# A change to a kernel

A Trainium2 kernel in raw Bass for eight cores. Each change is traced through the code before it is run; then its result is given, and at the end why.

## The inputs

From the reference program:

~~~python
kernel_name = 'mk_decoder_postln_d2_seqx_r8_70b428'
~~~

The reference program's inputs, by name, type and shape, before any split over the cores:

~~~text
x: float32 [8, 256, 128]
ctx_1024: float32 [8, 512, 128]
L0_attn_Wq: float32 [128, 128]
L0_attn_bq: float32 [128]
L0_attn_Wk: float32 [128, 128]
L0_attn_bk: float32 [128]
L0_attn_Wv: float32 [128, 128]
L0_attn_bv: float32 [128]
L0_attn_Wo: float32 [128, 128]
L0_attn_norm_w: float32 [8]
L0_xattn_Wq: float32 [128, 128]
L0_xattn_bq: float32 [128]
L0_xattn_Wk: float32 [128, 128]
L0_xattn_bk: float32 [128]
L0_xattn_Wv: float32 [128, 128]
L0_xattn_bv: float32 [128]
L0_xattn_Wo: float32 [128, 128]
L0_xattn_bo: float32 [128]
L0_ffn_w1: float32 [512, 128]
L0_ffn_conv_w: float32 [512, 1, 3]
L0_ffn_conv_b: float32 [512]
L0_ffn_w2: float32 [128, 512]
L1_attn_wq: float32 [128, 128]
L1_attn_wk: float32 [128, 128]
L1_attn_wv: float32 [128, 128]
L1_attn_wgq: float32 [128, 64]
L1_attn_wgk: float32 [128, 64]
L1_attn_wgv: float32 [128, 64]
L1_attn_r_out_w: float32 [64, 128]
L1_attn_gate_local_w: float32 [16, 8]
L1_attn_gate_remote_w: float32 [16, 8]
L1_attn_w_out: float32 [128, 128]
L1_xattn_ln_g: float32 [128]
L1_xattn_ln_b: float32 [128]
L1_xattn_cln_g: float32 [128]
L1_xattn_cln_b: float32 [128]
L1_xattn_Wq: float32 [128, 1024]
L1_xattn_Wkv: float32 [128, 128]
L1_xattn_Wo: float32 [1024, 128]
L1_xattn_Wff1: float32 [128, 1024]
L1_xattn_Wff2: float32 [512, 128]
L1_ffn_up: float32 [8, 256, 128]
L1_ffn_gate: float32 [8, 256, 128]
L1_ffn_down: float32 [8, 128, 256]
L1_ffn_router: float32 [8, 128]
L1_ffn_w_up_s: float32 [256, 128]
L1_ffn_w_gate_s: float32 [256, 128]
L1_ffn_w_down_s: float32 [128, 256]
~~~

## The kernel

This version passes the check below. Parts that the changes do not touch are left out, as marked.

~~~python
from contextlib import ExitStack
import numpy as np
import concourse.bass as bass
from concourse import mybir
F32 = mybir.dt.float32
F16 = mybir.dt.float16
BF16 = mybir.dt.bfloat16
ALU = mybir.AluOpType
ACT = mybir.ActivationFunctionType
AX = mybir.AxisListType
NCORES, S, D, SC = 8, 256, 128, 512
P = 128
NT = S // P
NK = SC // P
# ... lines 15 to 22 left out
XH, XD = 16, 64
NP = XH // 2
FFC = HID // P
NE, EH = 8, 256
# ... lines 27 to 34 left out
LAYER = sum(UNITS)
LATENT_BANK = (7, 0)
RING = 6
LAG = (3, 3, 2, 2, 2, 5)
CAUSAL_LAG = (1, 2)
PER_GROUP = (1, 2)
def unit(L, t, i):
    g, kt = (i, 0) if t == 0 else (i // 2, i % 2 if L < 2 else 1 - i % 2)
    return LAYER * L + UNITS[0] * t + i, g, kt, WIN if (L, t, kt) == (2, 1, 0) else P
ON_POOL = (10, 170)
def on_pool(t, i):
# ... lines 46 to 52 stand in the diff
        if on_diagonal(t_, i_):
            causal_made[on_pool(t_, i_)] += 1
            CAUSAL_COUNT[t_, i_] = causal_made[on_pool(t_, i_)]
HEAD_STEP = HG * ROWS + DH
# ... lines 57 to 63 stand in the diff
AT_10 = (0, 1, 2, 3, 4, 4, 5, 5)
AT_11 = (0, 3, 2, 8, 0, 1, 3, 3, 9)
def units_before(L, t):
    return LAYER * L + UNITS[0] * t
def groups_before(L, t):
    return NG * (NT * (L - 1) + t)
def tile(t):
    return slice(t * P, t * P + P)
def spans(columns):
    at, n = {}, 0
    for name, width in columns:
# ... lines 75 to 77 left out
W_LOADS = (
    [("qkv0", 384), ("o0", 128)],
    [("k1", 128), ("v1", 128), ("q1", 128), ("o1", 128), ("cols", 6)],
    [("q2", 128), ("k2", 128), ("v2", 128), ("gq", 64), ("gk", 64), ("gv", 64), ("rout", 128), ("o2", 128)],
    [("xk", 128), ("xv", 64), ("xq", XH * XD), ("xo", XH * XD), ("ff1", 2 * HID), ("ff2", HID)],
    [("router", NE), ("ugs", 2 * EH), ("downs", 2 * D), ("ug", NE * 2 * EH), ("down", 2 * NE * D)],
# ... lines 84 to 89 left out
C_COLS = [("cos", NT * DH), ("sin", NT * DH), ("head", HG), ("one", 1),
          ("latm", NLH), ("idx", NE), ("tri", P)]
C_AT, C_ALL = spans(C_COLS)
def decoder_program(nc, x, ctx, w, w12, rows, convrows, cst, out):
    with ExitStack() as st:
# ... lines 95 to 100 left out
        sig = Signals()
# ... lines 102 to 111 left out
        area = [sb(f"AREA{n}", [P, width]) for n, width in enumerate((4096, 4096, 3072, 3072, 2048))]
# ... lines 113 to 124 left out
        W2Q = sb("W2Q", [P, HID // P, D], BF16)
        TERN = view(0, 5 * HID, [2, HID])
        wsum = sb("wsum", [P, 2])
# ... lines 128 to 131 left out
        ones = sb("ones", [P, P])
# ... lines 133 to 138 left out
        GPROD = sb("GPROD", [P, 2, D])
        def weight(name):
            a, b = W_AT[name]
            return W[:, a:b]
# ... lines 143 to 151 left out
        XIN = sb("XIN", [P, NT, D])
        CTX = sb("CTX", [P, NK, D])
        CN = sb("CN", [P, NK, D])
        X = sb("X", [P, NT, D])
        Y = sb("Y", [P, NT, D])
        XN = sb("XN", [P, NT, D])
        XT = sb("XT", [P, S])
        ZT = sb("ZT", [P, S])
        XNT = sb("XNT", [P, S])
# ... lines 161 to 163 left out
        QK = view(1, 0 * 512, [NT, 2 * D])
        QR = view(1, 1 * 512, [NT, 2 * D])
        SQ = view(1, 2 * 512, [NT, 2 * D])
        QS = view(2, 0, [NT, 2 * D])
        ROT = view(1, 3 * 512, [NT, 2 * D])
# ... lines 169 to 177 left out
        V0 = sb("V0", [P, NT, D])
# ... lines 179 to 203 left out
        VX = sb("VX", [P, NK, XD])
        QHI = view(1, 0, [NP, 2 * S], F16)
        QX = view(1, 2048, [NP, 2 * S], F16)
        NMW = sb("NMW", [P, NP, 4], F16)
        PX = view(0, 0, [2, NK, 512])
        XS = VP[1][:].rearrange("p t n -> p (t n)")[:, 0:1024].rearrange("p (b n) -> p b n", b=2)
        ONE16 = sb("ONE16", [P, 2, XD], F16)
        XR = V0[:].rearrange("p t n -> p (t n)")
        OT = view(2, 0, [NP, S])
        FTH = view(3, 2048, [FFC, S])
        FF = view(2, 2048, [FFC, S])
        OHB = sb("OHB", [P, NT, NE], BF16)
        XM = view(3, 0, [NE, S])
# ... lines 217 to 220 left out
        HME = view(0, 0, [2, NE, S])
        warm_up = sb("warm_up", [P, 1])
        LN_LIFT = sb("LN_LIFT", [P, 1])
        RNDS = sb("RNDS", [P, 2])
        SM = sb("SM", [P, 512])
        PS = st.enter_context(nc.psum_tensor("PS", [P, 8, 512], F32))
        def bank(k, lo=0, n=512):
            return PS[:, k, lo:lo + n]
        def sm(a, n):
            return SM[:, a:a + n]
        STATS, MV, VAR, VAR2, RSTD, RSTD2 = 0, 36, 48, 54, 486, 492
        SSUM, RMS2, QMAX = 64, 128, 416
        AMAX, INV, SCALE, DESCALE = 192, 194, 196, 198
# ... lines 234 to 239 stand in the diff
        FF_BANK = (0, 0, 2, 0)
        QUERIES, KEYS_ = range(2)
        KEY_QUERY, QUERY_KEY0, QUERY_KEY1 = range(3)
        def q_bank(c):
            return 5 if c == 1 else 0
        def value_bank(c):
            return 1 if c == NP - 1 else 5
        def sum_bank(c):
            return 3 if c == NP - 1 else value_bank(c)
        def halves(a, part):
# ... lines 250 to 252 left out
        def _(sp):
# ... lines 254 to 270 left out
            for t in range(NT):
                sp.wait_ge(sig["out"], t + 1)
                sp.dma_start(out[:, t, :], X[:, t, :]).then_inc(sig["stored"], 16)
            sp.wait_ge(sig["stored"], 16 * NT)
        @block.tensor
        def _(pe):
# ... lines 277 to 279 left out
            def single(name):
                done_once[0] += 1
                assert SINGLE_PS[name] == done_once[0]
                return sig["single_ps"], 1
            def nothing():
                pass
            def transpose_tiles(src, k, name, ready, counts):
                for t in range(NT):
                    pe.wait_ge(sig[ready], counts[t])
                    ins = tr(bank(k, t * P, P), src[:, t, :], ident[:])
                ins.then_inc(sig[name], 1)
# ... lines 291 to 299 left out
            def keep_warm(place, k=None):
                n = scored[0]
                if FILL.get(place) and k is None and n >= 2:
                    pe.wait_ge(sig["p"], n - 1)
                for _ in range(FILL.get(place, 0)):
                    mm(bank(4 + n % 2 if k is None else k, 0, P), identb[:], identb[:], start=True, stop=True)
# ... lines 306 to 373 left out
            def square_scales():
# ... lines 375 to 378 left out
                ins.then_inc(*single("rmsT"))
# ... lines 380 to 386 left out
            def attention(L, t, side=(), at=()):
                lag, weighed = LAG[2 * L + t], 0
                for i in range(UNITS[t] + lag):
                    keep_warm((L, t, i))
# ... lines 391 to 400 left out
            def out_project(L, t):
                o, w_ = bank(t, P, P), weight(("o0", "o1", "o2")[L])
# ... lines 403 to 410 left out
            def x_transpose(t, ready, n):
                transpose_tile(X, t, "xT_ps", ready, t + 1)
            def queries1(t):
                pe.wait_ge(sig["xT"], 2 + t + 1)
                mm(bank(t, P, P), weight("q1"), XT[:, tile(t)], start=True, stop=True).then_inc(sig["qc_ps"], 1)
# ... lines 416 to 424 left out
            def to_ffn(t):
                return [nothing, lambda: out_project(1, t), lambda: transpose_tile(Y, t, "xsT_ps", "xs", t + 1)]
# ... lines 427 to 436 left out
            keep_warm("start")
# ... lines 438 to 441 left out
            for t in range(NT):
                keep_warm(("qkv", t))
                pe.wait_ge(sig["xT"], t + 1)
                mm(bank(2 + t, 0, 384), XT[:, tile(t)], weight("qkv0"), start=True, stop=True).then_inc(sig["qkv_ps"], 1)
            transpose_tiles(CTX, 6, "cT_ps", "ctx_in", (16, 16))
            def stacks(t):
                keep_warm(("stacks", t))
                pe.wait_ge(sig["ident"], 2)
                pe.wait_ge(sig["qe" if t == 0 else "qe_pool"], 1)
                for n, e in enumerate((QE, KE)):
# ... lines 452 to 454 left out
            def keys1():
# ... lines 456 to 458 left out
                mm(bank(2, 0, S), weight("k1"), CTXT[:], start=True, stop=True).then_inc(*single("kc"))
            def key_stack(t):
                pe.wait_ge(sig["kc"], 1)
# ... lines 462 to 464 left out
            def values1():
                pe.wait_ge(sig["qkT"], 4)
                for t in range(NT):
                    ins = mm(bank(1, t * P, P), CTXT[:, tile(t)], weight("v1"), start=True, stop=True)
                ins.then_inc(*single("v1"))
            def weight_sums():
                pe.wait_ge(sig["wabs"], 1)
                pe.wait_ge(sig["v1"], 1)
                mm(bank(1, 0, 2), ones[:], wsum[:], start=True, stop=True).then_inc(*single("wsum"))
# ... lines 474 to 483 left out
            keep_warm(("ffn", 1))
# ... lines 485 to 489 left out
            for k in range(NK):
                ins = tr(bank(6, k * P, P), CN[:, k, :], ident[:])
            ins.then_inc(*single("cnT"))
# ... lines 493 to 496 left out
                ins.then_inc(sig["hT_ps"], 1)
            keep_warm(("ffn", 2))
            turn_hidden(0)
            pe.wait_ge(sig["cnT"], 1)
            pe.wait_ge(sig["w_in3"], 16)
            mm(bank(7), weight("xk"), CNT[:], start=True, stop=True).then_inc(*single("xk"))
            turn_hidden(1)
            pe.wait_ge(sig["w2q"], 1)
            for t in range(NT):
                pe.wait_ge(sig["hT"], t + 1)
# ... lines 507 to 512 stand in the diff
            def queries_keys2(t):
                pe.wait_ge(sig["xT"], 4 + t + 1)
                pe.wait_ge(sig["w_in2"], 16)
                mm(bank(t, P, P), weight("q2"), XT[:, tile(t)], start=True, stop=True)
                mm(bank(t, 2 * P, P), weight("k2"), XT[:, tile(t)], start=True, stop=True).then_inc(sig["qc_ps"], 1)
            def query_stack2(t):
                pe.wait_ge(sig["qc"], 2 + t + 1)
                stack(t, QUERIES, t).then_inc(sig["q_ps"], 1)
            def key_stack2(t):
                pe.wait_ge(sig["qc"], 2 + t + 1)
                pe.wait_ge(*((sig["ks2"], 1) if t else (sig["xkv"], 1)))
                stack(6, KEYS_, t).then_inc(sig["k_ps"], 1)
            def values2(t):
                pe.wait_ge(sig["wg"], 1)
                pe.wait_ge(sig["q"], 2 + t + 1)
                mm(bank(t, 0, P), XT[:, tile(t)], weight("v2"), start=True, stop=True)
                for a in range(2):
                    ins = mm(bank(t, P + a * P, P), WGT[:, a, :], XT[:, tile(t)], start=True, stop=True)
                ins.then_inc(sig["v2_ps"], 1)
            def latent_stacks():
                pe.wait_ge(sig["xp"], 1)
                pe.wait_ge(sig["xkl"], 1)
                mm(PS[0:64, 7, 0:S], weight("gq"), XT[:], start=True, stop=True)
                mm(PS[0:64, 7, S:S + NL], weight("gk"), XP[:, 0:NL], start=True, stop=True)
                mm(PS[:, 7, S + NL:S + 2 * NL], XP[:], weight("gv"), start=True, stop=True).then_inc(*single("g"))
# ... lines 538 to 557 left out
            def latent_out():
                pe.wait_ge(sig["remT"], NT)
                mm(bank(LATENT_BANK[1], 0, S), weight("rout")[0:64, :], REMT[:], start=True, stop=True).then_inc(sig["rem2_ps"], 1)
# ... lines 561 to 563 left out
            keep_warm(("window", 0))
# ... lines 565 to 630 left out
            def first_wide_q(t):
                pe.wait_ge(sig["xnT"], t + 1)
                mm(bank(FIRST_Q_BANK[t], t * P, P), weight("xq")[:, 0:P], XNT[:, tile(t)], start=True, stop=True).then_inc(sig["xq0_ps"], 1)
            def wide_q(c):
                if c > 1:
                    pe.wait_ge(sig["ql"], 1 if c == 2 else c)
                mm(bank(q_bank(c), 0, S), weight("xq")[:, c * P:c * P + P], XNT[:], start=True, stop=True).then_inc(sig["xq_ps"], 1)
# ... lines 638 to 648 left out
            def wide_max_pair(c, m):
# ... lines 650 to 652 left out
                for k, keys in enumerate((KHL, KHX)):
                    rows_ = slice(XD * k, XD * k + XD)
# ... lines 655 to 661 left out
            def wide_scores(c, kt):
                n = NK * c + kt
# ... lines 664 to 671 left out
            def wide_weigh(c):
                pe.wait_ge(sig["px"], NK * c + NK)
                if 0 < c < NP - 1:
                    pe.wait_ge(sig["oT"], c)
                for kt in range(NK):
                    for h in range(2):
                        ins = mm(PS[h * XD:(h + 1) * XD, value_bank(c), 0:S], VX[:, kt, :], PX[:, c % 2, kt, h * S:h * S + S],
                                 start=kt == 0, stop=kt == NK - 1, skip_group_check=True)
                ins.then_inc(sig["pvx_ps"], 1)
            def wide_sums(c):
                pe.wait_ge(sig["xsum"], c + 1)
                for part, one in enumerate((ONE16[:, 0].bitcast(BF16), ONE16[:, 1])):
                    for h in range(2):
                        ins = mm(PS[h * XD:(h + 1) * XD, sum_bank(c), S:2 * S], one, halves(XS[:, c % 2], part)[:, h * S:h * S + S],
                                 start=part == 0, stop=part == 1, skip_group_check=True)
                ins.then_inc(sig["den_ps"], 1)
            def wide_out(c):
                pe.wait_ge(sig["oT"], c + 1)
                for t in range(NT):
                    mm(bank(7, t * P, P), OT[:, c, t * P:t * P + P], weight("xo")[:, c * P:c * P + P],
                       start=c == 0 and t == 0, stop=False, skip_group_check=True)
            def wide_ff(i):
                if i == 0:
                    pe.wait_ge(sig["ql"], NP)
                elif i == 2:
                    pe.wait_ge(sig["xmax"], 4 * NP)
# ... lines 698 to 700 left out
                mm(bank(o, 0, S), weight("ff1")[:, i * P:i * P + P], XNT[:], start=True, stop=True)
                mm(bank(o, S, S), weight("ff1")[:, HID + i * P:HID + i * P + P], XNT[:], start=True, stop=True).then_inc(sig["ff_ps"], 1)
            def wide_ff_out(i):
                pe.wait_ge(sig["ff"], i + 1)
                for t in range(NT):
                    ins = mm(bank(7, t * P, P), FF[:, i, t * P:t * P + P], weight("ff2")[:, i * P:i * P + P],
# ... lines 707 to 710 left out
            for n, step in enumerate(to_wide(1)):
                keep_warm(("to_wide", n))
# ... lines 713 to 715 left out
            keep_warm("wide")
# ... lines 717 to 721 left out
            for c in range(NP):
# ... lines 723 to 725 left out
                if c + 1 < NP:
# ... lines 727 to 730 left out
                if c + 2 < NP:
                    wide_q(c + 2)
                else:
                    wide_ff(c + 2 - NP)
                wide_scores(c, 2)
                wide_scores(c, 3)
                if c + 1 < NP:
# ... lines 738 to 744 left out
                if c + 1 < NP:
                    wide_row(c + 1)
                if c >= 2:
                    wide_out(c - 2)
            wide_ff(3)
            wide_sums(NP - 1)
            wide_weigh(NP - 1)
            wide_ff_out(0)
            wide_ff_out(1)
            wide_out(NP - 2)
            wide_ff_out(2)
# ... lines 756 to 779 stand in the diff
                        if i == 0 and part == 0 and e % 2 == 0:
                            pe.wait_ge(sig["xm"], e // 2 + 1)
                        ins = mm(bank(i, part * S, S), weight("ug")[:, e * 512 + c * P:e * 512 + c * P + P], XM[:, e, :],
                                 start=e == 0, stop=e == NE - 1)
                    if i == 0 and part == 0:
                        shared_up(3).then_inc(*single("us"))
                ins.then_inc(sig["ug_ps"], 1)
                if i == 0:
                    pe.wait_ge(sig["hs"], 1)
                    for t in range(NT):
                        for c in range(2):
                            mm(bank(2 + t, 0, P), HS[:, c, t * P:t * P + P], weight("downs")[:, c * D:c * D + D],
                               start=c == 0, stop=False, skip_group_check=True)
            keep_warm("hidden5", 0)
            for c in range(2):
                for t in range(NT):
                    for e in range(NE):
                        pe.wait_ge(sig["hme"], c * NE // 2 + e // 2 + 1)
                        ins = mm(bank(2 + t, 0, P), HME[:, c, e, tile(t)], weight("down")[:, (c * NE + e) * D:(c * NE + e + 1) * D],
                                 start=False, stop=c == 1 and e == NE - 1, skip_group_check=True)
# ... lines 800 to 802 left out
        def _(act):
            f = nc.scalar.activation
            did = Steps("act_step")
            def nothing():
                pass
            def copy_xT(n, t=None):
                act.wait_ge(sig["xT_ps"], n)
                if t is None:
                    f(XT[:], bank(0, 0, S), ACT.Copy).then_inc(*did("xT"))
                else:
                    f(XT[:, tile(t)], bank(t, 0, P), ACT.Copy).then_inc(*did("xT"))
# ... lines 814 to 829 left out
            def copy_queries(k, n, t):
                act.wait_ge(sig["q_ps"], n)
                f(QT[:, :, tile(t)], bank(k).rearrange("p (g n) -> p g n", g=NG), ACT.Copy).then_inc(*did("q"))
# ... lines 833 to 835 left out
            def copy_xsT(t):
                act.wait_ge(sig["xsT_ps"], t + 1)
                f(XST[:, 1 + t * P:1 + t * P + P], bank(t, 0, P), ACT.Copy).then_inc(*did("xsT"))
# ... lines 839 to 844 left out
            def high_queries(t):
                act.wait_ge(sig["roped" if t == 0 else "roped_pool"], 1)
                for n, (e, parts) in enumerate(((KE, slice(0, 2)), (QE, slice(0, 3, 2)))):
                    f(e[:, t].rearrange("p h (a e) -> p h a e", e=DH)[:, :, parts, :],
                      QR[:, t, (1 - n) * D:(2 - n) * D].rearrange("p (h e) -> p h e", e=DH).unsqueeze(2).to_broadcast([P, NH, 2, DH]),
                      ACT.Copy).then_inc(*did("qkhi"))
# ... lines 851 to 853 left out
            def stacks(t):
                act.wait_ge(sig["qkT_ps"], t + 1)
                for n, dst in ((1, K0), (0, Q0)):
                    f(dst[:, :, tile(t)], bank(t).bitcast(F16)[:, n * 512:n * 512 + 512].rearrange("p (g n) -> p g n", g=NG),
                      ACT.Copy).then_inc(*did("qkT"))
            def high_keys():
                act.wait_ge(sig["single_ps"], SINGLE_PS["kc"])
# ... lines 861 to 864 left out
            def square_scales():
                act.wait_ge(sig["single_ps"], SINGLE_PS["rmsT"])
                f(RMST[:], bank(0, 0, S), ACT.Copy).then_inc(*did("rmsT"))
            high_queries(0)
            act.wait_ge(sig["cT_ps"], 1)
            f(CTXT[:], bank(6, 0, S), ACT.Copy).then_inc(*did("cT"))
# ... lines 871 to 881 left out
                f(TH[:, t], bank(2 + t), ACT.Tanh, scale=0.5).then_inc(*did("th"))
            act.wait_ge(sig["hscale"], 1)
            f(U[:, 0, :], U[:, 0, :], ACT.Identity, scale=sm(SCALE, 1), bias=RNDS[:, 0:1]).then_inc(*did("rounded"))
            act.wait_ge(sig["rounded"], 1)
            f(HQ[:, 0, :], U[:, 0, :], ACT.Identity, bias=RNDS[:, 1:2]).then_inc(*did("hq_act"))
            act.wait_ge(sig["single_ps"], SINGLE_PS["cnT"])
            f(CNT[:], bank(6), ACT.Identity, scale=column(2), bias=column(3)).then_inc(*did("cnT"))
            for t in range(NT):
                act.wait_ge(sig["hT_ps"], t + 1)
                f(HT[:, t, :], bank(4 + t).bitcast(BF16)[:, 0:512], ACT.Copy).then_inc(*did("hT"))
            act.wait_ge(sig["single_ps"], SINGLE_PS["xk"])
# ... lines 893 to 899 stand in the diff
            def gates2(t):
                act.wait_ge(sig["v2"], t + 1)
                f(GATE[:, :, tile(t)], bank(t, P, 2 * P).rearrange("p (a n) -> p a n", a=2), ACT.Tanh, scale=0.5).then_inc(*did("gate"))
            def second_keys():
                act.wait_ge(sig["k_ps"], 4)
                f(KS[:, :, tile(1)], bank(6).rearrange("p (g n) -> p g n", g=NG), ACT.Identity, bias=const("one")).then_inc(*did("ks2_act"))
            def second_key_stacks():
                act.wait_ge(sig["ks2_act"], 1)
                for j in range(HG):
                    f(K4[0][:, j, :, tile(1)], KS[:, :, tile(1)], ACT.Identity, scale=const("head")[:, j:j + 1]).then_inc(
# ... lines 910 to 913 left out
            def latent_copy(t):
                act.wait_ge(sig["lpT_ps"], t + 1)
                f(LPT[:, t], bank(LATENT_BANK[t]), ACT.Copy).then_inc(*did("lpT"))
            def latent_back(t):
                act.wait_ge(sig["remT_ps"], t + 1)
                f(REMT[:, tile(t)], PS[0:64, LATENT_BANK[t], 0:P], ACT.Copy).then_inc(*did("remT"))
            def normed(t):
                act.wait_ge(sig["xnT_ps"], t + 1)
                f(XNT[:, tile(t)], bank(t, 0, P), ACT.Identity, scale=column(0), bias=column(1)).then_inc(*did("xnT"))
            def to_wide(t):
                return [nothing, nothing, lambda: normed(t)]
            def latent_queries():
                act.wait_ge(sig["latkv"], 1)
                f(GQT[:], PS[0:64, 7, 0:S], ACT.Copy).then_inc(*did("gqT"))
# ... lines 928 to 957 left out
            def high_half(c, h, k, part, name):
                for to in range(2):
                    f(QHI[to * XD:(to + 1) * XD, c, h * S + part.start:h * S + part.stop], PS[h * XD:(h + 1) * XD, k, part], ACT.Copy).then_inc(
# ... lines 961 to 973 left out
            def wide_row(c):
                act.wait_ge(sig["row_ps"], c + 1)
                f(QX[0:1, c, :], PS[0:1, 6, :], ACT.Copy).then_inc(*did("row"))
            def wide_exp(c, kt):
                act.wait_ge(sig["sx_ps"], NK * c + kt + 1)
# ... lines 979 to 981 left out
                f(PX[:, c % 2, kt, :], bank(3 + (NK * c + kt) % 2), ACT.Exp, scale=float(XD) ** -0.5, bias=LN_LIFT[:]).then_inc(*did("px"))
# ... lines 983 to 986 left out
            wide_row(0)
            for c in range(NP):
                for kt in range(NK):
                    if kt == 2:
                        if c + 2 < NP:
                            wide_high(c + 2)
                        else:
                            wide_tanh(c + 2 - NP)
                    wide_exp(c, kt)
                if c + 1 < NP:
# ... lines 997 to 1002 stand in the diff
            for i in range(2):
                act.wait_ge(sig["ug_ps"], i + 1)
                f(THM[:, i, :], bank(i, S, S), ACT.Tanh, scale=0.5).then_inc(*did("thm"))
        @block.gpsimd
        def _(pool):
            g_ = nc.gpsimd
            did = Steps("pool_step")
            def settle():
                pool.wait_ge(*did.latest())
            for m in (ident, identb, ident16):
# ... lines 1013 to 1023 left out
            g_.memset(ones[:], 1.0).then_inc(*did("pool_set"))
            g_.memset(VP[0][:], 0.0).then_inc(*did("vp_set"))
            def inverse_root(width, b=0, again=False):
                pool.wait_ge(sig["var"], did.count.get("rstd", 0) + 1)
                if again:
                    g_.tensor_tensor(sm(RSTD2 + b, width), sm(VAR2 + b, width), powm[:, 0:width], ALU.pow).then_inc(*did("rstd2"))
                g_.tensor_tensor(sm(RSTD + b, width), sm(VAR + b, width), powm[:, 0:width], ALU.pow).then_inc(*did("rstd"))
# ... lines 1031 to 1081 left out
            def rotated():
# ... lines 1083 to 1091 left out
                g_.tensor_tensor(QR[:, 1], QR[:, 1], ROT[:, 1], ALU.add).then_inc(*did("roped_pool"))
                settle()
                qq, kk = (QR[:, 1, a * D:a * D + D].rearrange("p (h e) -> p h e", e=DH) for a in range(2))
# ... lines 1095 to 1103 left out
            def ternary(n):
                pool.wait_ge(sig["wcl"], 1)
                t = TERN[:, n, :]
                g_.tensor_scalar(t, RAW12[:, n * HID:(n + 1) * HID], wcl[:, 2 + n:3 + n], ROUND, ALU.mult, ALU.add).then_inc(*did())
                settle()
                g_.tensor_scalar(t, t, -ROUND, 1.0, ALU.add, ALU.min).then_inc(*did())
# ... lines 1110 to 1120 left out
            inverse_root(NK, CTX_BLOCK)
# ... lines 1122 to 1127 left out
            def wide_sums(c):
                if c >= 2:
                    pool.wait_ge(sig["den_ps"], c - 1)
                pool.wait_ge(sig["px"], NK * c + 2)
                g_.tensor_tensor(XS[:, c % 2], PX[:, c % 2, 0], PX[:, c % 2, 1], ALU.add).then_inc(*did())
                for kt in range(2, NK):
                    settle()
                    pool.wait_ge(sig["px"], NK * c + kt + 1)
                    g_.tensor_tensor(XS[:, c % 2], XS[:, c % 2], PX[:, c % 2, kt], ALU.add).then_inc(*did("xadd" if kt == NK - 1 else None))
                settle()
                g_.tensor_tensor(halves(XS[:, c % 2], 1), XS[:, c % 2], halves(XS[:, c % 2], 0), ALU.subtract).then_inc(*did("xsum"))
            for c in range(NP):
# ... lines 1140 to 1144 left out
        def _(dve):
            v = nc.vector
            did = Steps("dve_step")
            def settle():
                dve.wait_ge(*did.latest())
            def norm_stats(src, tiles, block=0, again=False):
                for t in tiles:
                    v.bn_stats(sm(STATS + 6 * (block + t), 6), src[:, t, :]).then_inc(*did())
                settle()
                v.memset(sm(PAD, 1), 0.0)
                for t in tiles:
                    v.bn_aggr(sm(MV + 2 * (block + t), 2), sm(STATS + 6 * (block + t), 6)).then_inc(*did())
                settle()
                b, n = block + tiles[0], len(tiles)
                var = sm(MV + 2 * b, 2 * n).rearrange("p (t a) -> p t a", a=2)[:, :, 1]
                if again:
                    v.tensor_scalar(sm(VAR2 + b, n), var, 1.0 + EPS, EPS * EPS, ALU.mult, ALU.add).then_inc(*did())
                v.tensor_scalar(sm(VAR + b, n), var, EPS, None, ALU.add).then_inc(*did("var"))
                return did.count["var"]
            def norm_apply(dst, src, tiles, n, name, root=None):
                dve.wait_ge(sig["rstd" if root is None else "rstd2"], n)
                for t in tiles:
                    v.tensor_scalar(dst[:, t, :], src[:, t, :], sm(MV + 2 * t, 1), sm((RSTD if root is None else root) + t, 1), ALU.subtract, ALU.mult).then_inc(*did(name))
                settle()
            norms = {}
            def residual(L, t):
                dve.wait_ge(sig["o_ps"], 2 * L + t + 1)
                ps = bank(t, P, P)
                if L == 0:
                    v.scalar_tensor_tensor(out=Y[:, t, :], in0=XIN[:, t, :], scalar=2.0, in1=ps, op0=ALU.mult, op1=ALU.add).then_inc(*did())
                else:
                    v.tensor_tensor(Y[:, t, :], ps, X[:, t, :], ALU.add).then_inc(*did())
                settle()
                norms[L, t] = norm_stats(Y, (t,), again=L == 2)
            def head_stacks(L, t, src):
                for j in range(HG):
                    v.tensor_scalar(K4[L % 2][:, j, :, tile(t)], src[:, :, tile(t)], const("head")[:, j:j + 1], None, ALU.mult).then_inc(
# ... lines 1182 to 1203 left out
            def max_unit(L, t, u):
# ... lines 1205 to 1208 left out
                v.tensor_reduce(rows_, bank(2 + m % 2, 0, nh * nk).rearrange("p (j n) -> p j n", j=nh), AX.X, ALU.max,
# ... lines 1210 to 1213 left out
            def shift(L, t, g):
                dve.wait_ge(sig["nmT_ps"], groups_before(L, t) + g + 1)
                q = QT[:, g, tile(t)]
                v.tensor_tensor(q, q, bank(t).bitcast(F16)[:, 0:P], ALU.add).then_inc(*did("qs"))
# ... lines 1218 to 1243 left out
            def scaled(t):
                dve.wait_ge(sig["qkv_ps"], t + 1)
                v.tensor_tensor(QK[:, t], bank(2 + t, 0, 2 * D), row("b0")[:, 0:2 * D], ALU.add).then_inc(*did("qk"))
                settle()
                qmax, inv = sm(QMAX + 32 * t, 32), sm(RMS2 + 32 * t, 32)
                heads = QK[:, t].rearrange("p (a e) -> p a e", e=DH)
                v.tensor_reduce(qmax, heads, AX.X, ALU.max, apply_absolute_value=True).then_inc(*did())
# ... lines 1251 to 1258 left out
            def raw_values(t):
                v.tensor_tensor(V0[:, t], bank(2 + t, 2 * D, D), row("b0")[:, 2 * D:3 * D], ALU.add).then_inc(*did("qkv_used"))
            def rotated():
# ... lines 1262 to 1269 left out
                v.tensor_tensor(QR[:, 0], QR[:, 0], ROT[:, 0], ALU.add).then_inc(*did("roped"))
                settle()
                qq, kk = (QR[:, 0, a * D:a * D + D].rearrange("p (h e) -> p h e", e=DH) for a in range(2))
# ... lines 1273 to 1279 left out
            def squared_norms():
                dve.wait_ge(sig["sq"], NT)
                v.tensor_reduce(sm(SSUM, 64), SQ[:].rearrange("p t (a e) -> p (t a) e", e=DH), AX.X, ALU.add).then_inc(*did())
                v.tensor_tensor(sm(QMAX, 64), sm(QMAX, 64), sm(QMAX, 64), ALU.mult).then_inc(*did())
                settle()
                v.tensor_scalar(sm(SSUM, 64), sm(SSUM, 64), 1.0 / DH, RMS_EPS, ALU.mult, ALU.add).then_inc(*did())
                settle()
                v.reciprocal(sm(SSUM, 64), sm(SSUM, 64)).then_inc(*did())
                settle()
                v.scalar_tensor_tensor(out=sm(RMS2, 64), in0=sm(SSUM, 64), scalar=1.0 / LIFT, in1=sm(QMAX, 64), op0=ALU.mult,
                                       op1=ALU.mult).then_inc(*did())
                settle()
            def first_values():
                dve.wait_ge(sig["vp_set"], 1)
                for t in range(NT):
                    rk = sm(RMS2 + 32 * t + NH, NH).rearrange("p (g j) -> p g j", j=HG)
                    v.tensor_tensor(value_places(0, t), by_head(V0[:, t]),
                                    rk.unsqueeze(3).to_broadcast([P, NG, HG, DH]), ALU.mult).then_inc(*did("v0" if t else None))
                for t in range(NT):
                    v.tensor_copy(RMSQ[:, t, :].rearrange("p (j g e) -> p j g e", j=HG, e=DH),
                                  sm(RMS2 + 32 * t, NH).rearrange("p (g j) -> p j g", j=HG).unsqueeze(3).to_broadcast([P, HG, NG, DH])).then_inc(
                                      *did("rms" if t else None))
            def low_keys():
                dve.wait_ge(sig["kc_hi"], 1)
                v.scalar_tensor_tensor(out=HL[:, 1, KEYS_, :], in0=bank(2, 0, S), scalar=column(4), in1=HL[:, 0, KEYS_, :],
                                       op0=ALU.add, op1=ALU.subtract).then_inc(*did("kc"))
            def raw_values1():
                dve.wait_ge(sig["single_ps"], SINGLE_PS["v1"])
                dve.wait_ge(sig["rows_in1"], 16)
                dve.wait_ge(sig["vp_set"], 2)
                for t in range(NT):
                    v.tensor_tensor(value_places(1, t), by_head(bank(1, t * P, P)), by_head(row("bv1")), ALU.add).then_inc(*did("v1" if t else None))
            def weight_sums():
                dve.wait_ge(sig["w12_in"], 16)
                for n in range(2):
                    v.tensor_reduce(wsum[:, n:n + 1], RAW12[:, n * HID:(n + 1) * HID], AX.X, ALU.add,
                                    apply_absolute_value=True).then_inc(*did("wabs" if n else None))
            def weight_scales():
                dve.wait_ge(sig["single_ps"], SINGLE_PS["wsum"])
                v.tensor_scalar(wcl[:, 0:2], bank(1, 0, 2), 1.0 / (D * HID), 1e-5, ALU.mult, ALU.max).then_inc(*did())
# ... lines 1320 to 1322 left out
            def first_out(t):
                weighed(0, t)
                dve.wait_ge(sig["rmsT"], 1)
                v.tensor_tensor(ZT[:, tile(t)], bank(6 + t, 0, P), RMST[:, tile(t)], ALU.mult).then_inc(*did("zT"))
            def low_queries1(t):
                dve.wait_ge(sig["qc_hi"], t + 1)
                v.scalar_tensor_tensor(out=HL[:, 1, QUERIES, tile(t)], in0=bank(t, P, P), scalar=column(5), in1=HL[:, 0, QUERIES, tile(t)],
                                       op0=ALU.add, op1=ALU.subtract).then_inc(*did("qc"))
            def to_second(t):
                return [lambda: first_out(t), lambda: residual(0, t), lambda: norm_apply(X, Y, (t,), norms[0, t], "x1"),
                        lambda: low_queries1(t), nothing]
            def second_stacks():
                dve.wait_ge(sig["ks"], 2)
                for j in range(HG):
                    v.tensor_scalar(K4[1][:, j], KS[:], const("head")[:, j:j + 1], None, ALU.mult).then_inc(*did("k4_1" if j == HG - 1 else None))
# ... lines 1338 to 1350 left out
            def scales(t, back, name=None):
                col = [sm(c + t, 1) for c in (AMAX, INV, SCALE)]
# ... lines 1353 to 1357 left out
            def quantised(t):
                v.tensor_scalar(X[:, t, :], Y[:, t, :], sm(MV + 2 * t, 1), None, ALU.subtract).then_inc(*did())
                settle()
                v.tensor_reduce(sm(AMAX + t, 1), X[:, t, :], AX.X, ALU.max, apply_absolute_value=True).then_inc(*did())
                dve.wait_ge(sig["rstd"], norms[1, t])
                settle()
                v.tensor_scalar(sm(AMAX + t, 1), sm(AMAX + t, 1), sm(RSTD + t, 1), 1e-5, ALU.mult, ALU.max).then_inc(*did())
                v.tensor_scalar(X[:, t, :], X[:, t, :], sm(RSTD + t, 1), None, ALU.mult).then_inc(*did())
                settle()
                scales(t, lambda: v.tensor_scalar(sm(DESCALE + t, 1), sm(AMAX + t, 1), 1.0 / 127.0, None, ALU.mult).then_inc(*did()))
                v.tensor_scalar(Y[:, t, :], X[:, t, :], sm(SCALE + t, 1), ROUND, ALU.mult, ALU.add).then_inc(*did())
                settle()
                v.tensor_scalar(Y[:, t, :], Y[:, t, :], -ROUND, sm(DESCALE + t, 1), ALU.add, ALU.mult).then_inc(*did("xs"))
# ... lines 1371 to 1373 left out
            def context_stats():
                norms["context"] = norm_stats(CTX, range(NK), CTX_BLOCK)
# ... lines 1376 to 1378 left out
            dve.wait_ge(sig["rstd"], norms["context"])
            for t in range(NK):
                b = CTX_BLOCK + t
                v.tensor_scalar(CN[:, t, :], CTX[:, t, :], sm(MV + 2 * b, 1), sm(RSTD + b, 1), ALU.subtract, ALU.mult).then_inc(
                    *did("cn" if t == NK - 1 else None))
            dve.wait_ge(sig["w_in2"], 16)
            v.tensor_tensor(GPROD[:], weight("q2").unsqueeze(1).to_broadcast([P, 2, D]), row("gates").rearrange("p (a n) -> p a n", a=2),
                            ALU.mult).then_inc(*did())
            settle()
            v.tensor_reduce(WG[:], GPROD[:].rearrange("p a (h e) -> p (a h) e", e=DH), AX.X, ALU.add).then_inc(*did())
# ... lines 1389 to 1393 left out
            for t in range(NT):
                dve.wait_ge(sig["th"], t + 1)
                v.scalar_tensor_tensor(out=U[:, t, :], in0=TH[:, t, :], scalar=1.0, in1=bank(2 + t), op0=ALU.add, op1=ALU.mult).then_inc(*did())
                settle()
                v.tensor_reduce(sm(AMAX + t, 1), U[:, t, :], AX.X, ALU.max, apply_absolute_value=True).then_inc(*did())
                settle()
                v.tensor_scalar(sm(AMAX + t, 1), sm(AMAX + t, 1), 2e-5, None, ALU.max).then_inc(*did())
                settle()
                scales(t, lambda: v.tensor_scalar(sm(DESCALE + t, 1), sm(AMAX + t, 1), 0.5 / 127.0, wcl[:, 1:2], ALU.mult,
# ... lines 1403 to 1405 left out
                v.tensor_scalar(U[:, t, :], U[:, t, :], sm(SCALE + t, 1), ROUND, ALU.mult, ALU.add).then_inc(*did())
                settle()
                v.tensor_scalar(HQ[:, t, :], U[:, t, :], -ROUND, None, ALU.add).then_inc(*did("hq"))
# ... lines 1409 to 1412 left out
            for t in range(NT):
                dve.wait_ge(sig["f_ps"], t + 1)
                v.scalar_tensor_tensor(out=Y[:, t, :], in0=bank(t, 0, P), scalar=sm(DESCALE + t, 1), in1=X[:, t, :],
                                       op0=ALU.mult, op1=ALU.add).then_inc(*did())
                settle()
                norms[3, t] = norm_stats(Y, (t,))
            def chunk_sums(t):
                dve.wait_ge(sig["xT"], 4 + t + 1)
                a = slice(t * NL // 2, (t + 1) * NL // 2)
                v.tensor_reduce(XP[:, a], XT[:, tile(t)].rearrange("p (n a) -> p n a", a=LCH), AX.X, ALU.add).then_inc(*did())
# ... lines 1423 to 1429 left out
            def keys2(t):
                dve.wait_ge(sig["k_ps"], 2 + t + 1)
                v.tensor_scalar(KS[:, :, tile(t)], bank(6).rearrange("p (g n) -> p g n", g=NG), const("one"), None, ALU.add).then_inc(*did("ks2"))
# ... lines 1433 to 1436 left out
            def latent_stacks():
                dve.wait_ge(sig["single_ps"], SINGLE_PS["g"])
# ... lines 1439 to 1445 left out
            def latent_max(t):
                dve.wait_ge(sig["ls_ps"], t + 1)
                v.tensor_reduce(sm(LMAX + 8 * t, 8), bank(LATENT_BANK[t]).rearrange("p (h n) -> p h n", n=NL), AX.X, ALU.max).then_inc(*did())
            def latent_less(t):
                settle()
                v.tensor_tensor(LP[:, t].rearrange("p (h n) -> p h n", n=NL), bank(LATENT_BANK[t]).rearrange("p (h n) -> p h n", n=NL),
                                sm(LMAX + 8 * t, 8).unsqueeze(2).to_broadcast([P, NLH, NL]), ALU.subtract).then_inc(*did("ls"))
            def latent_norm(t):
                dve.wait_ge(sig["rem_ps"], t + 1)
                rsrc = bank(LATENT_BANK[t], 0, 72).rearrange("p (a e) -> p a e", e=9)
                rec = sm(LREC + 8 * t, 8)
# ... lines 1457 to 1460 left out
            def gates():
                dve.wait_ge(sig["gate"], NT)
                v.tensor_scalar(GATE[:], GATE[:], 1.0, 0.5, ALU.add, ALU.mult).then_inc(*did())
# ... lines 1464 to 1472 left out
            def second_norm(t):
                norm_apply(XN, Y, (t,), t + 1, "xn", RSTD2)
            def to_wide(t):
                return [lambda: third_out(t), lambda: residual(2, t), lambda: second_norm(t)]
            norm_apply(X, Y, (0,), norms[3, 0], "x3")
            wide_keys()
            norm_apply(X, Y, (1,), norms[3, 1], "x3")
# ... lines 1480 to 1519 left out
            def first_wide_high(t):
                dve.wait_ge(sig["xq0_ps"], t + 1)
                for to in range(2):
                    v.tensor_copy(QHI[to * XD:(to + 1) * XD, 0, S + t * P:S + t * P + P], PS[XD:P, FIRST_Q_BANK[t], tile(t)]).then_inc(
                        *did("qb" if to else None))
                settle()
            def low_halves(c, k, part, name):
                for h in range(2):
                    a = slice(h * S + part.start, h * S + part.stop)
                    v.tensor_tensor(QX[64:128, c, a], PS[h * XD:(h + 1) * XD, k, part], QHI[h * XD:(h + 1) * XD, c, a], ALU.subtract).then_inc(
                        *did(name if h else None))
            def first_wide_low(t):
                dve.wait_ge(sig["qh" if t else "qh0"], 1)
                low_halves(0, FIRST_Q_BANK[t], tile(t), "ql" if t else None)
            def wide_low(c):
                dve.wait_ge(sig["qh"], c + 1)
                low_halves(c, q_bank(c), slice(0, S), "ql")
            def wide_max(c, m):
# ... lines 1538 to 1543 stand in the diff
                    settle()
                v.reciprocal(XR, bank(sum_bank(c), S, S)).then_inc(*did())
                settle()
                dve.wait_ge(sig["pvx_ps"], c + 1)
                v.tensor_tensor(OT[:, c, :], bank(value_bank(c), 0, S), XR, ALU.mult).then_inc(*did("oT"))
            def wide_ff(i):
                dve.wait_ge(sig["fth"], i + 1)
                v.scalar_tensor_tensor(out=FTH[:, i, :], in0=FTH[:, i, :], scalar=1.0, in1=bank(FF_BANK[i], S, S), op0=ALU.add, op1=ALU.mult).then_inc(*did())
                settle()
                v.scalar_tensor_tensor(out=FF[:, i, :], in0=FTH[:, i, :], scalar=0.5, in1=bank(FF_BANK[i], 0, S), op0=ALU.mult, op1=ALU.mult).then_inc(*did("ff"))
            steps = to_wide(1)
# ... lines 1555 to 1562 left out
            wide_max(0, FIRST_MAXIMA[3])
            first_wide_low(0)
            first_wide_low(1)
            wide_low(1)
            for c in range(NP):
                if c >= 2:
                    wide_norm(c - 2)
                if c + 1 < NP:
                    for m in range(4):
                        wide_max(c + 1, m)
                if c + 2 < NP:
# ... lines 1574 to 1579 stand in the diff
            wide_ff(2)
            wide_norm(NP - 2)
# ... lines 1582 to 1590 stand in the diff
            eq = sm(ONEHOT, 16).rearrange("p (t e) -> p t e", t=NT)
            idx = const("idx").unsqueeze(1).to_broadcast([P, NT, NE])
# ... lines 1593 to 1599 stand in the diff
            settle()
# ... lines 1601 to 1606 stand in the diff
            ths = THS[:].rearrange("p c n -> p (c n)")
            v.scalar_tensor_tensor(out=ths, in0=ths, scalar=1.0, in1=bank(3), op0=ALU.add, op1=ALU.mult).then_inc(*did())
            settle()
            v.scalar_tensor_tensor(out=HS[:].rearrange("p c n -> p (c n)"), in0=ths, scalar=0.5, in1=bank(2), op0=ALU.mult, op1=ALU.mult).then_inc(*did("hs"))
            for i in range(2):
                dve.wait_ge(sig["thm"], i + 1)
                v.scalar_tensor_tensor(out=THM[:, i, :], in0=THM[:, i, :], scalar=1.0, in1=bank(i, S, S), op0=ALU.add, op1=ALU.mult).then_inc(*did())
                settle()
                v.scalar_tensor_tensor(out=HM[:, i, :], in0=THM[:, i, :], scalar=0.5, in1=bank(i, 0, S), op0=ALU.mult, op1=ALU.mult).then_inc(*did())
                settle()
                for e in range(0, NE, 2):
# ... lines 1618 to 1620 left out
            for t in range(NT):
                dve.wait_ge(sig["d_ps"], t + 1)
                v.tensor_tensor(Y[:, t, :], bank(2 + t, 0, P), X[:, t, :], ALU.add).then_inc(*did())
                settle()
                last[t] = norm_stats(Y, (t,))
                if t:
                    norm_apply(X, Y, (0,), last[0], "out")
            norm_apply(X, Y, (1,), last[1], "out")
def kernel(**inputs):
# ... lines 1630 to 1636 left out
    def by_row_tile(a):
        return a.reshape(NG, HG, DH, -1).transpose(1, 0, 2, 3).reshape(D, -1)
    wkv = g["L1_xattn_Wkv"]
    up, gate, down = g["L1_ffn_up"], g["L1_ffn_gate"], g["L1_ffn_down"]
    pieces = dict(
        qkv0=cat(g["L0_attn_Wq"].T, g["L0_attn_Wk"].T, g["L0_attn_Wv"].T), o0=by_row_tile(g["L0_attn_Wo"].T),
        k1=g["L0_xattn_Wk"].T, v1=g["L0_xattn_Wv"].T, q1=g["L0_xattn_Wq"].T, o1=by_row_tile(g["L0_xattn_Wo"].T),
# ... lines 1644 to 1648 left out
        xk=cat(wkv[:, 0:XD], wkv[:, 0:XD]), xv=wkv[:, XD:], xq=g["L1_xattn_Wq"],
        xo=chunks(g["L1_xattn_Wo"]), ff1=g["L1_xattn_Wff1"], ff2=chunks(g["L1_xattn_Wff2"]),
        router=g["L1_ffn_router"].T, ugs=cat(g["L1_ffn_w_up_s"].T, g["L1_ffn_w_gate_s"].T), downs=chunks(g["L1_ffn_w_down_s"].T),
        ug=np.concatenate([up, gate], axis=1).transpose(2, 0, 1).reshape(D, NE * 2 * EH),
        down=down.transpose(2, 0, 1).reshape(2, P, NE * D).transpose(1, 0, 2).reshape(P, 2 * NE * D),
# ... lines 1654 to 1666 left out
    constants = dict(
        cos=chunks(cos), sin=chunks(sin), head=p[:, None] // ROWS == np.arange(HG)[None, :],
        one=p[:, None] % ROWS == ONE_ROW,
        latm=(p[:, None] // DH == np.arange(NLH)[None, :]) / LCH, idx=np.broadcast_to(np.arange(NE) - NE, (P, NE)),
# ... lines 1671 to 1679 left out
    xs = np.ascontiguousarray(g["x"].reshape(NCORES, NT, P, D).transpose(0, 2, 1, 3))
    ctxs = np.ascontiguousarray(g["ctx_1024"].reshape(NCORES, NK, P, D).transpose(0, 2, 1, 3))
    per_core = [dict(x=xs[n], ctx=ctxs[n], **arrays) for n in range(NCORES)]
    nc = bacc.Bacc("TRN2", target_bir_lowering=False, num_devices=1)
    ins = {k: nc.dram_tensor(f"in_{k}", a.shape, mybir.dt.from_np(a.dtype), kind="ExternalInput").ap() for k, a in per_core[0].items()}
    o = nc.dram_tensor("out_x", (P, NT, D), F32, kind="ExternalOutput").ap()
# ... lines 1686 to 1688 left out
    return np.ascontiguousarray(y.transpose(0, 2, 1, 3)).reshape(NCORES, S, D)
~~~

## The check

Each version is built for the chip and then run in the instruction-level simulator with its race detector on. The run must end, and the outputs must be finite and agree with the reference within bounds. A version can fail by a data race, a semaphore race, a deadlock, NaN or inf, wrong values, a read of memory that it has not written, or a refusal by the build. The simulator fills memory that was never written with NaN and refuses most reads of bytes that still belong to an earlier tile.

## Change 1, to the kernel above

~~~diff
--- before.py
+++ after.py
@@ -46,7 +46,7 @@
     return ON_POOL[t] >> i & 1 == 1
 def on_diagonal(t, i):
     return t == 0 or i % 2 == 1
-SINGLE_PS = {name: n + 1 for n, name in enumerate(("kc", "rmsT", "v1", "wsum", "cnT", "xk", "xv", "g", "rt", "us"))}
+SINGLE_PS = {name: n + 1 for n, name in enumerate(("kc", "rmsT", "v1", "wsum", "cnT", "xk", "rc", "xv", "g", "rt", "us"))}
 CAUSAL_COUNT, causal_made = {}, [0, 0]
 for t_ in range(2):
     for i_ in range(UNITS[t_]):
@@ -57,7 +57,7 @@
 FILL = {
     'start': 10, ('qkv', 1): 1, ('stacks', 0): 28, ('stacks', 1): 1, (0, 0, 0): 49, (0, 0, 1): 8, (0, 0, 5): 8,
     ('ffn', 1): 18, ('ffn', 2): 24, ('window', 0): 8, ('to_wide', 0): 8, ('to_wide', 1): 4, ('to_wide', 2): 34,
-    'norm': 34,
+    'sum5': 8, 'logits': 8, 'norm': 16,
 }
 AT_00 = (0, 2, 3, 4)
 AT_01 = (2, 2, 5, 5, 6, 6, 7, 1, 1, 2, 3, 4, 8, 8, 10)
@@ -234,6 +234,7 @@
         LMAX, LREC = 232, 248
         XREC, LOGMAX, ONEHOT, FIRST = 336, 344, 352, 368
         PAD = 400
+        RSUM, RCENT = 200, 208
         CTX_BLOCK = NT
         FIRST_MAXIMA = (0, 2, 1, 3)
         FIRST_Q_BANK = (0, 7)
@@ -507,6 +508,8 @@
                 for c in range(FFC):
                     ins = mm(bank(t, 0, P), HT[:, t, c * P:c * P + P], W2Q[:, c, :], start=c == 0, stop=c == FFC - 1)
                 ins.then_inc(sig["f_ps"], 1)
+            pe.wait_ge(sig["w_in4"], 16)
+            mm(bank(6, NK * XD, NE), ones[:], weight("router"), start=True, stop=True).then_inc(*single("rc"))
             for k in range(NK):
                 ins = mm(bank(6, k * XD, XD), CNT[:, k * P:k * P + P], weight("xv"), start=True, stop=True)
             ins.then_inc(*single("xv"))
@@ -756,24 +759,27 @@
             wide_out(NP - 1)
             wide_ff_out(3)
             pe.wait_ge(sig["px"], NP * NK)
+            keep_warm("sum5", 4)
+            transpose_tiles(Y, 5, "yT_ps", "y5", (1, 1))
+            keep_warm("logits", 4)
+            pe.wait_ge(sig["yT"], 1)
+            pe.wait_ge(sig["rcent"], 1)
+            for t in range(NT):
+                ins = mm(bank(1, t * NE, NE), XNT[:, t * P:t * P + P], sm(RCENT, NE), start=True, stop=True)
+            ins.then_inc(*single("rt"))
             keep_warm("norm", 4)
             transpose_tiles(X, 0, "xT_ps", "x5", (1, 2))
-            pe.wait_ge(sig["xT"], 7)
-            pe.wait_ge(sig["w_in4"], 16)
-            for t in range(NT):
-                ins = mm(bank(1, t * NE, NE), XT[:, t * P:t * P + P], weight("router"), start=True, stop=True)
-            ins.then_inc(*single("rt"))
             def shared_up(c):
                 return mm(bank(2 + c // 2, (c % 2) * S, S), weight("ugs")[:, c * P:c * P + P], XT[:], start=True, stop=True)
-            for c in range(3):
-                shared_up(c)
-            keep_warm("chosen", 4)
             pe.wait_ge(sig["oh"], 1)
             for e in range(NE):
                 for t in range(NT):
                     ins = mm(bank(4 + e // 2, (e % 2) * S + t * P, P), OHB[:, t, e:e + 1].to_broadcast([P, P]), identb[:], start=True, stop=True)
                 if e % 2:
                     ins.then_inc(sig["mb_ps"], 1)
+            pe.wait_ge(sig["xT"], 7)
+            for c in range(3):
+                shared_up(c)
             for i in range(2):
                 for part, c in enumerate((i, 2 + i)):
                     for e in range(NE):
@@ -893,7 +899,9 @@
             f(KHL[0:64, :], PS[0:64, 7, :], ACT.Copy).then_inc(*did())
             f(KHX[64:128, :], PS[64:128, 7, :], ACT.Copy).then_inc(*did("khi"))
             act.wait_ge(sig["single_ps"], SINGLE_PS["xv"])
-            f(VX[:], bank(6, 0, NK * XD).rearrange("p (k d) -> p k d", k=NK), ACT.Copy).then_inc(*did("xkv"))
+            f(VX[:], bank(6, 0, NK * XD).rearrange("p (k d) -> p k d", k=NK), ACT.Copy).then_inc(*did())
+            act.wait_ge(sig["single_ps"], SINGLE_PS["rc"])
+            f(sm(RSUM, NE), bank(6, NK * XD, NE), ACT.Copy).then_inc(*did("xkv"))
             def high_parts2(t):
                 act.wait_ge(sig["qc_ps"], 2 + t + 1)
                 f(HL[:, 0, :, tile(t)], bank(t, P, 2 * P).rearrange("p (a n) -> p a n", a=2), ACT.Copy).then_inc(*did("qc_hi"))
@@ -997,6 +1005,8 @@
                     wide_row(c + 1)
             wide_tanh(2)
             wide_tanh(3)
+            act.wait_ge(sig["yT_ps"], 1)
+            f(XNT[:], bank(5, 0, S), ACT.Copy).then_inc(*did("yT"))
             copy_xT(7)
             act.wait_ge(sig["single_ps"], SINGLE_PS["us"])
             f(THS[:].rearrange("p c n -> p (c n)"), bank(3), ACT.Tanh, scale=0.5).then_inc(*did("ths"))
@@ -1538,6 +1548,10 @@
                 n = 4 * c + (m if c else FIRST_MAXIMA.index(m))
                 dve.wait_ge(sig["xmx_ps"], n + 1)
                 v.tensor_reduce(NMW[:, c, m:m + 1], bank(1 + n % 2 if n else 3), AX.X, ALU.max, negate=True).then_inc(*did("xmax"))
+            def centred_router():
+                dve.wait_ge(sig["xkv"], 1)
+                v.scalar_tensor_tensor(out=sm(RCENT, NE), in0=sm(RSUM, NE), scalar=-1.0 / D, in1=weight("router"), op0=ALU.mult,
+                                       op1=ALU.add).then_inc(*did("rcent"))
             def wide_norm(c):
                 dve.wait_ge(sig["den_ps"], c + 1)
                 if c == NP - 1:
@@ -1574,6 +1588,8 @@
                     wide_low(c + 2)
                 else:
                     wide_ff(c + 2 - NP)
+                if c == NP - 1:
+                    centred_router()
                 if c == 0:
                     for t in range(NT):
                         norm_apply(X, Y, (t,), norms[2, t], "x4")
@@ -1582,9 +1598,9 @@
             wide_norm(NP - 1)
             wide_ff(3)
             dve.wait_ge(sig["y_ps"], 1)
-            v.tensor_tensor(Y[:], bank(7, 0, S).rearrange("p (t n) -> p t n", t=NT), X[:], ALU.add).then_inc(*did())
+            v.tensor_tensor(Y[:], bank(7, 0, S).rearrange("p (t n) -> p t n", t=NT), X[:], ALU.add).then_inc(*did("y5"))
             settle()
-            norm_apply(X, Y, range(NT), norm_stats(Y, range(NT)), "x5")
+            norms["head"] = norm_stats(Y, range(NT))
             dve.wait_ge(sig["single_ps"], SINGLE_PS["rt"])
             lg = bank(1, 0, NT * NE).rearrange("p (t e) -> p t e", t=NT)
             mx, first = sm(LOGMAX, 2), sm(FIRST, 2)
@@ -1593,7 +1609,7 @@
             v.tensor_reduce(mx, lg, AX.X, ALU.max).then_inc(*did())
             settle()
             v.tensor_tensor(eq, lg, mx.unsqueeze(2).to_broadcast([P, NT, NE]), ALU.is_equal).then_inc(*did())
-            settle()
+            norm_apply(X, Y, range(NT), norms["head"], "x5")
             v.tensor_tensor(eq, eq, idx, ALU.mult).then_inc(*did())
             settle()
             v.tensor_reduce(first, eq, AX.X, ALU.min).then_inc(*did())
@@ -1601,6 +1617,8 @@
             v.tensor_tensor(OHB[:], idx, first.unsqueeze(2).to_broadcast([P, NT, NE]), ALU.is_equal).then_inc(*did("oh"))
             for e in range(0, NE, 2):
                 dve.wait_ge(sig["mb_ps"], e // 2 + 1)
+                if e == 0:
+                    dve.wait_ge(sig["xT"], 7)
                 v.tensor_tensor(XM[:, e:e + 2, :], XT[:].unsqueeze(1).to_broadcast([P, 2, S]), bank(4 + e // 2).rearrange("p (e n) -> p e n", n=S),
                                 ALU.mult).then_inc(*did("xm"))
             dve.wait_ge(sig["ths"], 1)
~~~

### Trace

1. Hunks in order.
 - `SINGLE_PS` gains `rc` between `xk` and `xv`, so later numbers move up by one.
 - `FILL`: `norm` drops to 16; `sum5` and `logits` are added.
 - `RSUM, RCENT = 200, 208` in SM.
 - PE: a ones-by-router matmul into bank 6, columns 256 to 263, behind `w_in4`.
 - PE tail: Y is transposed into bank 5, logits come from XNT and RCENT in bank 1, the X transpose moves after them, masks precede `shared_up`, and the wait on `xT` moves.
 - ACT: a RSUM copy now carries `xkv`; bank 5 is copied to XNT (`yT`).
 - DVE: `centred_router`; signal `y5`; `norm_apply` moves between the two eq steps; a wait on `xT` 7 appears before XM.

2. Numbering of `single_ps`. PE issues kc, rmsT, v1, wsum, cnT, xk, then rc = 7, xv = 8, g = 9, rt = 10, us = 11. The assertion in `single` compares exactly this order. The rc matmul is printed before the xv loop, and rt before us. Consumers index by name, so all printed waits shift together.

3. Are SM columns 200 to 215 free? Printed ranges: STATS 0-35, MV 36-47, VAR 48-53, VAR2 54-59, SSUM 64-127, RMS2 128-191, AMAX to DESCALE 192-199, LMAX 232-247, LREC 248-263, XREC 336 onward, QMAX 416-479, RSTD 486 onward. Columns 200 to 231 carry no named block. The two new ranges are 200-207 and 208-215, which do not overlap.

4. The rc matmul. `mm(bank(6, NK * XD, NE), ones[:], weight("router"), ...)`: K = 128, M = 128, N = 8, columns 256 to 263 of a 512-column bank. Bank 6 held the CN transposes, read by ACT into CNT; PE passed `pe.wait_ge(sig["cnT"], 1)` before the xk matmul, so that read is over. The next four xv matmuls fill columns 0 to 255 with `start=True`. Does their start wipe rc? The Trainium skill's PSUM page says `first_mm` clears has_written bits over the bank, not data; nothing accumulates onto columns 256 to 263, so the values stay. `ones` was already an operand of the wsum matmul.

5. Can the earlier wait on `w_in4` stall for ever? The SP load lines are left out. The printed width of all five loads is 512 + 518 + 832 + 3776 + 6920 = 12558 columns, about 49 KiB, held as one W buffer; no printed line ties that load to a later phase. This cannot be closed from the printed code, and nothing printed makes a cycle.

6. ACT side. It waits xv (8), copies VX with `did()`, waits rc (7, already true), copies bank 6 columns 256 to 263 into SM 200-207 and signals `xkv`. PE reads bank 6 no more before this, and its next write, `key_stack2(0)`, waits `xkv`. Is VX covered, now that its own copy does not carry `xkv`? ScalarE's queue is strict FIFO by the PSUM page, and the later copy carries the signal. `xkv` is still raised once, so its threshold 1 holds.

7. `centred_router` runs on DVE at c = 7, after `wide_ff(1)`. It reads RSUM (ACT, ordered by `xkv`) and the router weights. The DMA is not waited for directly, but `xkv` follows rc on PE, which waited `w_in4`; the chain orders it. Both SBUF inputs start at partition 0. Result: router minus its column sum over D.

8. Is the algebra right? The ones matmul gives each of the 128 partitions the sum over d of router[d, e]. Y times (router − sum/D) equals (Y − mean(Y)) times router. The old logits were this times rstd, one positive factor per token. The index of the maximum is unchanged, and lines after rt use only `is_equal` with the maximum. Rounding could flip a very near tie only.

9. PE tail. `sum5` writes bank 4 after px reaches 32, so exp has left banks 3 and 4. Y transposes wait y5 >= 1 for both tiles; y5 covers the whole of `Y[:]`. Bank 5 was last read by `wide_norm(6)`; PE `wide_out(7)` waits oT >= 8, later than that. `yT_ps` reaches 1 once, on the second tile. ACT then copies columns 0 to 255 to XNT. Is anything still reading XNT? Its readers, `first_wide_q`, `wide_q` and `wide_ff`, are PE matmuls issued before the transposes; matmuls finish in program order, so `yT_ps` covers them.

10. Logits: waits yT 1 and rcent 1, then bank 1 columns 0-7 and 8-15. Bank 1 held pvx of c = 7, read by DVE before oT = 8. Both operands are fp32 in SBUF, which is legal. DVE waits rt (10) before reading.

11. Deadlock question over the tail. DVE: y5, stats (var), wait rt. PE: y5, yT_ps, wait yT. ACT: after `wide_tanh(3)`, wait yT_ps, raise yT, then `copy_xT(7)`. PE: rt, then wait x5 1 and 2. DVE: mx, eq, then `norm_apply` waits rstd, which Pool raises from var. x5 = 1, 2 follow; PE transposes to bank 0, ACT raises xT 7. DVE raises oh without needing xT. PE waits oh, makes masks, then waits xT 7. No cycle.

12. DVE hazards: eq is written, then `norm_apply` writes X twice and settles on the second x5, and `eq * idx` follows. The eq write lies earlier on a strict FIFO engine than the instruction waited for. MV was settled inside `norm_stats`. X's earlier reader, the Y addition, was settled at y5. Y is next written after `d_ps`, far later than PE's transposes of it.

13. Banks under the masks. e = 0..7 use 4, 4, 5, 5, 6, 6, 7, 7. Bank 5: the ACT copy ended before yT 1, which PE waited. Bank 7: DVE read ended at y5. Bank 4 held only fill writes. Bank 6: last ACT reader was `wide_row(7)`, before the exps of c = 7 that px 32 covers. Meanwhile DVE reads bank 4 after `mb_ps` 1 while PE writes 5, a different bank.

14. `shared_up(0..2)` writes banks 2, 2, 3. Bank 3's sum of c = 7 was read before oT 8; bank 2's ff part before ff 4, which `wide_ff_out(3)` waited. The ug matmuls write bank 0 after PE saw xT 7, so ACT's read is over. Bank 1 is written at i = 1, after xm, hence after DVE read the logits.

15. XT before XM: previously rt implied xT 7; now that link is gone. `if e == 0: dve.wait_ge(sig["xT"], 7)` restores it, and the later e values follow on the same queue.

16. Weighing. No printed line yields a race, cycle or wrong value. The riskiest access is the DVE read of XT after rt lost its dependence on xT, closed by the wait in step 15; next is XNT reuse, closed by `yT_ps`. What remains is the unseen SP issue of load 4, and near ties in the router. The forecast is that the version passes.

Verdict before the run: it passes the check (chance of passing: 88 in 100).

### Result

The version passed the check. It also gave the right result on a Trainium2 chip.

## Why change 1 passed

A near version failed with a data race:

~~~text
PsumBankConflict: PSUM bank conflict (core 0): Activation READ(PS) and the earlier PE WRITE(PS) both use PSUM bank 6, partitions 0-31, and nothing orders them: the earlier instruction is PE instruction #533 and engine Activation is only synchronized with PE instructions through #532.
Prior Instruction I-800 :  PE Matmult wait:S[w_in4]>=16 out=[dt.float32@PS_set+3328:[[4096, 128], [1, 8]]] in=[dt.float32@W_set+5638:[[12558, 128], [1, 8]], dt.float32@ones_set:[[128, 128], [1, 128]]] start_tensor_calc=True stop_tensor_calc=True tile_size=(128, 128) tile_position=(0, 0)  update:S[single_ps]++1
[cut]
~~~

From that version to this one:

~~~diff
--- before.py
+++ after.py
@@ -47,5 +47,5 @@
 def on_diagonal(t, i):
     return t == 0 or i % 2 == 1
-SINGLE_PS = {name: n + 1 for n, name in enumerate(("kc", "rmsT", "v1", "wsum", "cnT", "xk", "xv", "rc", "g", "rt", "us"))}
+SINGLE_PS = {name: n + 1 for n, name in enumerate(("kc", "rmsT", "v1", "wsum", "cnT", "xk", "rc", "xv", "g", "rt", "us"))}
 CAUSAL_COUNT, causal_made = {}, [0, 0]
 for t_ in range(2):
@@ -509,9 +509,9 @@
                     ins = mm(bank(t, 0, P), HT[:, t, c * P:c * P + P], W2Q[:, c, :], start=c == 0, stop=c == FFC - 1)
                 ins.then_inc(sig["f_ps"], 1)
+            pe.wait_ge(sig["w_in4"], 16)
+            mm(bank(6, NK * XD, NE), ones[:], weight("router"), start=True, stop=True).then_inc(*single("rc"))
             for k in range(NK):
                 ins = mm(bank(6, k * XD, XD), CNT[:, k * P:k * P + P], weight("xv"), start=True, stop=True)
             ins.then_inc(*single("xv"))
-            pe.wait_ge(sig["w_in4"], 16)
-            mm(bank(6, NK * XD, NE), ones[:], weight("router"), start=True, stop=True).then_inc(*single("rc"))
             def queries_keys2(t):
                 pe.wait_ge(sig["xT"], 4 + t + 1)
~~~

The easiest place to break is bank 6. The change adds an `rc` matmul into columns 256 to 263, beside the xv results in columns 0 to 255 that Activation copies into `VX`. The columns are disjoint, but the PSUM page says that two engines on one bank and quadrant collide whatever the address.

This version issues `mm(bank(6, NK * XD, NE), ...)` before the xv loop and numbers `rc` 7 and `xv` 8. `act.wait_ge(sig["single_ps"], SINGLE_PS["xv"])` therefore waits for 8. The TensorE page says matmuls complete in program order, so both `rc` and xv are done before the first read, and the later `rc` wait already holds. Then `key_stack2(0)` waits for `xkv`, which the second copy raises.

The near version numbered `xv` 7 and `rc` 8 and issued `rc` last. Its message shows Activation synchronized with PE only through #532, while PE #533 writes `PS_set+3328`, that is 6 × 512 + 256, and carries its own update of `single_ps`. The part of the message shown does not print the reader, but the code settles it: the `VX` copy reads bank 6 behind the xv wait alone, whereas the RSUM copy waits for `rc`, which would synchronize Activation through #533. The two swaps are all that differ.

In the tail, `dve.wait_ge(sig["xT"], 7)` restores the order that the `rt` wait used to imply; its removal is not run.

The trace in hindsight. The forecast was right. Step 6 comes nearest to deciding it, with "waits rc (7, already true)", but no step tests the `VX` read against an `rc` write in the same bank; between `rc` and the xv matmuls step 4 asks only about has_written bits. False: step 6, "PE reads bank 6 no more before this"; PE cannot read PSUM at all, and what matters is that it writes nothing there between the last xv matmul and the `xkv` wait. Step 5's widths recount to 12558, as the message prints. Its doubt about the early `w_in4` wait rested on left-out load lines; the finished run settles that it does not hang. Step 11 took Pool's raising of rstd from partly left-out lines. Step 16's near-tie doubt is settled for the tested inputs.

To carry over. When a matmul is added to a PSUM bank and quadrant that another engine reads, check that the reader's first wait covers that matmul too, or that the matmul is issued behind a wait for that read, even at disjoint columns; a later wait before the reader's second copy does not protect the first.
